# A change to a kernel

A Trainium2 kernel in raw Bass. Each change is traced through the code before it is run; then its result is given, and at the end why.

## The inputs

From the reference program:

~~~python
kernel_name = 'mk_seq_preln_d4_jaxref_r8_8ac91a'
~~~

The reference program's inputs, by name, type and shape:

~~~text
L0_attn_x: float32 [1, 2048, 128]
L0_attn_ln1_g: float32 [128]
L0_attn_ln1_b: float32 [128]
L0_attn_in_proj_w: float32 [128, 512]
L0_attn_conv_w: float32 [256, 1, 4]
L0_attn_conv_b: float32 [256]
L0_attn_x_proj_w: float32 [256, 40]
L0_attn_dt_proj_w: float32 [8, 256]
L0_attn_dt_proj_b: float32 [256]
L0_attn_A_log: float32 [256, 16]
L0_attn_D: float32 [256]
L0_attn_out_proj_w: float32 [256, 128]
L0_attn_ln2_g: float32 [128]
L0_attn_ln2_b: float32 [128]
L0_attn_ffn_w1: float32 [128, 512]
L0_attn_ffn_b1: float32 [512]
L0_attn_ffn_w2: float32 [512, 128]
L0_attn_ffn_b2: float32 [128]
L0_ffn_gate_w: float32 [128, 8]
L0_ffn_gate_b: float32 [8]
L0_ffn_w1: float32 [8, 128, 512]
L0_ffn_b1: float32 [8, 512]
L0_ffn_w2: float32 [8, 512, 128]
L0_ffn_b2: float32 [8, 128]
L1_attn_Wq: float32 [128, 128]
L1_attn_bq: float32 [128]
L1_attn_Wk: float32 [128, 128]
L1_attn_bk: float32 [128]
L1_attn_Wv: float32 [128, 128]
L1_attn_bv: float32 [128]
L1_attn_gamma: float32 [1]
L1_ffn_router_w: float32 [8, 128]
L1_ffn_w_gate: float32 [8, 128, 512]
L1_ffn_w_up: float32 [8, 128, 512]
L1_ffn_w_down: float32 [8, 512, 128]
L2_attn_Wq: float32 [128, 128]
L2_attn_bq: float32 [128]
L2_attn_Wk: float32 [128, 128]
L2_attn_bk: float32 [128]
L2_attn_Wv: float32 [128, 128]
L2_attn_bv: float32 [128]
L2_attn_Wo: float32 [128, 128]
L2_attn_bo: float32 [128]
L2_ffn_gate_w: float32 [128, 8]
L2_ffn_gate_b: float32 [8]
L2_ffn_w1: float32 [8, 128, 128]
L2_ffn_b1: float32 [8, 128]
L2_ffn_w2: float32 [8, 128, 128]
L2_ffn_b2: float32 [8, 128]
L2_ffn_w3: float32 [8, 128, 128]
L2_ffn_b3: float32 [8, 128]
L3_attn_w_qkv: float32 [128, 384]
L3_attn_w_o: float32 [128, 128]
L3_ffn_w1_w: float32 [512, 128]
L3_ffn_w1_s: float32 [512]
L3_ffn_w2_w: float32 [512, 128]
L3_ffn_w2_s: float32 [512]
L3_ffn_h1_w: float32 [512, 512]
L3_ffn_h1_s: float32 [512]
L3_ffn_h2_w: float32 [512, 512]
L3_ffn_h2_s: float32 [512]
L3_ffn_w3_w: float32 [128, 512]
L3_ffn_w3_s: float32 [128]
~~~

## The kernel

This version passes the check below. Parts that the changes do not touch are left out, as marked.

~~~python
from contextlib import ExitStack
import concourse.bass as bass
from concourse import mybir
F32 = mybir.dt.float32
BF16 = mybir.dt.bfloat16
U32 = mybir.dt.uint32
ALU = mybir.AluOpType
ACT = mybir.ActivationFunctionType
AX = mybir.AxisListType
ENGINE = mybir.EngineType
EVERY_ENGINE = [ENGINE.PE, ENGINE.Activation, ENGINE.Pool, ENGINE.DVE, ENGINE.SP]
P = 128
CT = 4
CW = CT * P
EPS = 1e-5
MASKED = -1.0e30
EXP_IS_ZERO = 104.0
PARTS = ("mamba", "moe0", "linear", "moe1", "decay", "deep", "window", "ffn3")
class Core:
    def __init__(self, nc, ctx, t):
        self.nc, self.ctx, self.t = nc, ctx, t
        self.N = t["x"].shape[0]
        self.T = self.N // P
        self.C = self.T // CT
        self.E = t["moe0_gate_w"].shape[1]
        self.L = 0
        self.bank = [ctx.enter_context(nc.psum_tensor(f"bank{i}", [P, 512], F32)) for i in range(8)]
        self.X = self.sb("X", [P, self.T, P])
        self.xnT = self.sb("xnT", [P, self.N])
        self.Q = 0
        self.sweeps = [range(0, CT), range(CT, self.T)]
        self.stats = self.sb("stats", [P, self.T, 6])
        self.meanvar = self.sb("meanvar", [P, self.T, 2])
        self.veps = self.sb("veps", [P, self.T])
        self.rstd = self.sb("rstd", [P, self.T])
        self.xn = self.sb("xn", [P, 2, CT, P])
# ... lines 37 to 39 left out
        self.mhalf = self.sb("mhalf", [P, 32])
# ... lines 41 to 43 left out
        self.ln_st = self.sem("ln_st")
        self.ln_mv = self.sem("ln_mv")
        self.ln_ve = self.sem("ln_ve")
        self.ln_rs = self.sem("ln_rs")
        self.ln_xn = self.sem("ln_xn")
        self.ln_tr = self.sem("ln_tr")
        self.ln_ev = self.sem("ln_ev")
        ROWS = (self.E * self.T + self.E) * P
# ... lines 52 to 56 left out
        self.step = self.sb("step", [P, max(self.T, self.E + 2 * self.T)])
# ... lines 58 to 66 left out
    def fill(self, sp):
        sp.wait_ge(self.made_blank, 1)
        E, REGION = self.E, self.REGION
        for n in ("moe0", "moe1"):
            for e in range(E):
                rows = self.slots[n][e * REGION:(e + 1) * REGION].rearrange("(b p) r -> p b r", p=P)
                sp.dma_start(rows, self.blank[:, e, None, :].to_broadcast([P, REGION // P, self.ROW])).then_inc(self.filled, 16)
            rows = self.slots[n][E * REGION:].rearrange("(b p) r -> p b r", p=P)
            sp.dma_start(rows, self.blank[:, E:2 * E, :]).then_inc(self.filled, 16)
    def sb(self, name, shape, dt=F32, ctx=None):
        return (ctx or self.ctx).enter_context(self.nc.sbuf_tensor(name, shape, dt))
    def sem(self, name):
        handle = self.nc.alloc_semaphore(name=name)
        self.part_sems.append(handle)
        return handle
    def end_part(self):
        self.nc.clear_and_free_semaphores(self.part_sems)
        self.nc.all_engine_barrier()
        self.part_sems = []
# ... lines 86 to 123 stand in the diff
        behind = 0 if bank is not None else 1
        if L > behind:
            pe.wait_ge(self.ln_ev, L - behind)
        dst = self.norm_bank(L) if bank is None else bank
        for i in range(CT):
            last = pe.transpose(dst[:, i * P:(i + 1) * P], self.xn[:, L % 2, i, :] if kept is None else kept[:, i, 0:P],
                                self.ident[:])
        last.then_inc(self.ln_tr, 1)
    def norm_bank(self, L):
        return self.bank[6 + L % 2]
    def norm_scalar(self, L, dst):
        self.nc.scalar.wait_ge(self.ln_tr, L + 1)
        self.nc.scalar.activation(dst, self.norm_bank(L)[:], ACT.Copy).then_inc(self.ln_ev, 1)
    def end_norm(self):
        self.L += self.C
        self.Q += len(self.sweeps)
def mamba(k):
    nc, t, N, C, T = k.nc, k.t, k.N, k.C, k.T
# ... lines 142 to 144 left out
    R = t["dt_proj_w"].shape[0]
# ... lines 146 to 148 left out
    BC = 2 * NS
    assert H == 2 and BC == 32 and R <= 32
    bank = k.bank
# ... lines 152 to 158 left out
    with tmp:
# ... lines 160 to 169 left out
        A = sb("A", [P, H, NS])
# ... lines 171 to 195 left out
        c_zero, c_id, c_more, c_warm = (k.sem("c_" + n) for n in ("zeroed", "ident", "more", "warm"))
        m_z, m_sel, m_xp = k.sem("m_zeroed"), k.sem("m_sel"), k.sem("m_xp4")
        s_st, s_mv, s_ve, s_rs, s_xn, s_tr, s_tev, s_xo = (
            k.sem("m_" + n) for n in ("stats", "meanvar", "veps", "rstd", "xn", "turned", "xT", "xo"))
        s_cw, s_tw, s_in, s_xc, s_z, s_zev = (k.sem("m_" + n) for n in ("taps_spread", "taps_w", "taps", "xc", "z", "sz"))
# ... lines 201 to 208 left out
        with nc.Block() as block:
# ... lines 210 to 234 left out
            def _(pool):
# ... lines 236 to 241 left out
                g.affine_select(out=k.ident[:], in_=k.ident[:], compare_op=ALU.not_equal, fill=1.0, base=0,
                                pattern=[[-1, P]], channel_multiplier=1).then_inc(c_id, 1)
# ... lines 244 to 452 left out
                def take_turned(c):
                    act.wait_ge(s_tr, c + 1)
                    nc.scalar.activation(xpad[:, PAD + c * CW:PAD + (c + 1) * CW], bank[7][:], ACT.Identity, bias=b1[:],
                                         scale=g1[:]).then_inc(s_tev, 1)
# ... lines 457 to 536 left out
            def _(sp):
                k.fill(sp)
            @block.tensor
            def _(pe):
                def spread(u):
                    c, n = divmod(u, NS)
                    wait(pe, q_dBx, u)
                    nc.tensor.matmul(b_bank[:], sel[:, n, :], BC3[:, cols(c)], start=True, stop=True).then_inc(q_b, 1)
                    wait(pe, q_cs, u)
                    if n == 4:
                        wait(pe, o_x1, c)
                    nc.tensor.matmul(c_bank[:], sel[:, NS + n, :], BC3[:, cols(c)], start=True, stop=True)\
                        .then_inc(q_c, 1)
# ... lines 550 to 630 left out
                def take_turned(c):
                    act.wait_ge(f_tr, c + 1)
                    nc.scalar.activation(k.xnT[:, cols(c)], b_bank[:], ACT.Identity, bias=b2[:], scale=g2[:])\
                        .then_inc(f_tev, 1)
# ... lines 635 to 755 left out
        last = nc.vector.max(top[:, i, :], src[:, i, :])
# ... lines 757 to 759 left out
        last = nc.vector.max_index(ti[:, i, :], top[:, i, :], src[:, i, :])
# ... lines 761 to 763 left out
def experts(k, name, gated):
    nc, t, C, T, E = k.nc, k.t, k.C, k.T, k.E
    L0, bank, pre = k.L, k.bank, name
# ... lines 767 to 769 left out
    NT = 2 * T + E - 1
# ... lines 771 to 774 left out
    sem = lambda n: k.sem(f"{name}_{n}")
# ... lines 776 to 795 left out
        place = [sb(f"place{j}", [P, T, E]) for j in range(2)]
        slotf = sb("slotf", [P, 2, T])
        slot = sb("slot", [P, 2 * T], U32)
        over, tiles, ends = sb("over", [P, E, T]), sb("tiles", [P, E]), sb("ends", [P, E])
        past, used = sb("past", [P, NT, E]), sb("used", [P, NT, E])
        who, gone, left, base = (sb(n, [P, NT]) for n in ("who", "gone", "left", "base"))
# ... lines 802 to 827 left out
            def _(sp):
                for dst, src in gates:
                    sp.dma_start(dst, src).then_inc(g_w, 16)
                for dst, src in weights:
                    sp.dma_start(dst, src).then_inc(s_w, 16)
# ... lines 833 to 845 left out
            def _(act):
                for c in range(C):
                    k.norm_scalar(L0 + c, k.xnT[:, c * CW:(c + 1) * CW])
                    tiles = slice(c * CT, (c + 1) * CT)
                    nc.scalar.activation(rows[1][:, tiles, 0:P], rows[0][:, tiles, 0:P], ACT.Copy).then_inc(s_same, 1)
                act.wait_ge(s_v, 2)
                nc.scalar.activation(ex[:], den[:], ACT.Exp).then_inc(g_ex, 1)
# ... lines 853 to 893 left out
                def step(ins):
                    nonlocal n
                    n += 1
                    ins.then_inc(s_v, 1)
                    dve.wait_ge(s_v, n)
# ... lines 899 to 1011 left out
            def _(pool):
                for i in range(NT):
                    pool.wait_ge(s_yw, i + 1)
                    index = xg[:, i % NB, P:P + 1].bitcast(U32)
                    nc.gpsimd.indirect_dma_start(answers, bass.IndirectOffsetOnAxis(index, 0), yw[:, i % NY, :], None)\
                        .then_inc(s_out[i % NY], 16)
# ... lines 1018 to 1124 left out
    nc, t, C, T = k.nc, k.t, k.C, k.T
    L0, bank = k.L, k.bank
# ... lines 1127 to 1129 left out
    sem = lambda n: k.sem("lin_" + n)
# ... lines 1131 to 1142 left out
        lw, s_g, s_p, s_v, s_m, s_h = (sem(n) for n in ("w", "g", "pow", "v", "m", "half"))
# ... lines 1144 to 1147 left out
            def _(sp):
                with nc.allow_non_contiguous_dma(reason="small weights"):
                    for dst, src in ((wqk[:, 0:P], t["lin_wqT"]), (wqk[:, P:2 * P], t["lin_wkT"]), (wv[:], t["lin_wv"]),
                                     (bqk[:, 0:P], t["lin_bq"].rearrange("(o d) -> o d", o=1)),
                                     (bqk[:, P:2 * P], t["lin_bk"].rearrange("(o d) -> o d", o=1)),
                                     (bv[:], t["lin_bv"].rearrange("(d o) -> d o", o=1)),
                                     (gam[:], t["lin_gamma"].partition_broadcast(P))):
                        sp.dma_start(dst, src).then_inc(lw, 16)
            @block.gpsimd
            def _(pool):
                nc.gpsimd.memset(half[:], -0.5).then_inc(s_h, 1)
                k.norm_pool()
                pool.wait_ge(s_h, 1)
                pool.wait_ge(s_v, 2)
                nc.gpsimd.tensor_tensor(nk[:], nk[:], half[:], ALU.pow).then_inc(s_p, 1)
            @block.scalar
            def _(act):
                for c in range(C):
                    k.norm_scalar(L0 + c, k.xnT[:, c * CW:(c + 1) * CW])
                act.wait_ge(s_T, 1)
                nc.scalar.activation(TQ[:], bank[0][:, 0:P], ACT.Copy).then_inc(s_TQ, 1)
# ... lines 1169 to 1249 left out
            def _(pe):
                for c in range(C):
                    if c >= 2:
                        pe.wait_ge(s_x, c - 1)
                    for i in range(CT):
                        dst = bank[c % 2][:, i * P:(i + 1) * P]
                        a = (c * CT + i) * P
                        nc.tensor.matmul(dst, k.xnT[:, a:a + P], M[:], start=True, stop=False)
                        last = nc.tensor.matmul(dst, k.ones[0:1, :], rrow[:], start=False, stop=True)
                    last.then_inc(s_o, 1)
            @block.vector
            def _(dve):
                for c in range(C):
                    dve.wait_ge(s_o, c + 1)
                    xt = k.X[:, c * CT:(c + 1) * CT, :]
                    nc.vector.tensor_tensor(xt, bank[c % 2][:].rearrange("p (i d) -> p i d", i=CT), xt, ALU.add)\
                        .then_inc(s_x, 1)
def deep(k):
    nc, t, C, T, E = k.nc, k.t, k.C, k.T, k.E
    L0, bank = k.L, k.bank
    RING, PROBS, COMB, START = 12, 8, 11, 12
    PARTS3 = 3 * E
    IND = 32
    tmp = ExitStack()
    sb = lambda n, shape, dt=F32: k.sb("deep_" + n, shape, dt, tmp)
    sem = lambda n: k.sem("deep_" + n)
    units = E * C
    with tmp:
# ... lines 1278 to 1296 left out
        s_z, s_sel = sem("zero"), sem("sel")
# ... lines 1298 to 1310 left out
        with nc.Block() as block:
            @block.sync
            def _(sp):
                with nc.allow_non_contiguous_dma(reason="small weights"):
                    for done, loads in ((g_w, ((gw[:], t["deep_gate_w"]),
                                               (gb[:], t["deep_gate_b"].rearrange("(e o) -> e o", o=1)))),
                                        (w_1, ((w1[:], mat("deep_w1")), (c1[:], col("deep_b1")))),
                                        (w_2, ((w2[:], mat("deep_w2")), (c2[:], col("deep_b2")))),
                                        (w_3, ((w3[:], mat("deep_w3")), (c3[:], col("deep_b3"))))):
                        for dst, src in loads:
                            sp.dma_start(dst, src).then_inc(done, 16)
            @block.gpsimd
            def _(pool):
                g = nc.gpsimd
                k.norm_pool()
                g.memset(sel[:], 0.0).then_inc(s_sel, 1)
                g.memset(v3[:], 0.0)
                g.memset(both[:], 0.0).then_inc(s_z, 1)
                for part in range(3):
                    pool.wait_ge(s_sel, part + 1)
                    g.affine_select(out=sel[:], in_=sel[:], compare_op=ALU.not_equal, fill=1.0, base=-E * part,
                                    pattern=[[-1, E], [0, P]], channel_multiplier=1).then_inc(s_sel, 1)
# ... lines 1333 to 1378 left out
                def spread(q):
                    e, c = divmod(q, C)
                    if q == 0:
                        pe.wait_ge(s_sel, 4)
                        pe.wait_ge(s_cte, 2)
                    wait(pe, s_pd, q - 1)
                    nc.tensor.matmul(bank[6 + q % 2][:], sel[:, e, :],
                                     bothT[0:PARTS3, c * CT:(c + 1) * CT, :].rearrange("p i q -> p (i q)"),
                                     start=True, stop=True).then_inc(s_sp, 1)
# ... lines 1388 to 1415 left out
                def take_turned(c):
                    act.wait_ge(k.ln_tr, L0 + c + 1)
                    nc.scalar.activation(k.xnT[:, c * CW:(c + 1) * CW], bank[7][:], ACT.Copy).then_inc(k.ln_ev, 1)
# ... lines 1419 to 1466 left out
            def _(dve):
# ... lines 1468 to 1481 left out
                def step(ins):
                    nonlocal n
                    n += 1
                    ins.then_inc(s_cb, 1)
                    dve.wait_ge(s_cb, n)
                wide = lambda a: a[:, :, None].to_broadcast([P, T, E])
# ... lines 1488 to 1519 left out
                def vstep(ins):
                    nonlocal m
                    m += 1
                    ins.then_inc(s_vs, 1)
                    dve.wait_ge(s_vs, m)
                dve.wait_ge(s_v, units)
                at = lambda a: v3[:, IND + a * E:IND + (a + 1) * E]
# ... lines 1527 to 1539 left out
def softmax_mixer(k, name, windowed):
    nc, t, C, T = k.nc, k.t, k.C, k.T
    bank = k.bank
    HEADS, HD = 16, P // 16
    G = HEADS // 2
    R, RV = 5, 7
    SLOTS = 8
    CONST = 6
    WINDOW = 64
    SCALE = float(HD) ** -0.5
    BW = WINDOW if windowed else P
# ... lines 1551 to 1553 left out
    sem = lambda n: k.sem(f"{name}_{n}")
    with tmp:
        wqkv = sb("wqkv", [P, 3 * P])
        bqkv = None if windowed else sb("bqkv", [P, 3 * P])
        wo = sb("wo", [P, P])
        bo = None if windowed else sb("bo", [P, P])
        MW = HW if windowed else P
        maskf = sb("maskf", [P, 2, MW])
        q_mask = sb("q_mask", [P, 2, MW], BF16)
        k_mask = sb("k_mask", [P, 2, MW], BF16)
        place = None if windowed else sb("place", [P, 2])
# ... lines 1565 to 1569 left out
        qp = [sb(f"qp{i}", [P, HEADS, SLOTS, HD], BF16) for i in range(2)]
        kp = [sb(f"kp{i}", [P, HEADS, SLOTS, HD], BF16) for i in range(2)]
        mp = sb("mp", [P, HEADS, SLOTS, HD], BF16)
        mx = sb("mx", [P, HEADS])
        mleft = sb("mleft", [P, 2, HEADS])
        V = sb("V", [P, RV, HEADS, 32])
        kT = sb("kT", [P, R, G, 2, P], BF16)
# ... lines 1577 to 1583 left out
        square = None if windowed else sb("square", [P, 2, HEADS, HD])
        norm2 = None if windowed else sb("norm2", [P, 2 * HEADS])
        norm2max = None if windowed else sb("norm2max", [P, 2 * HEADS])
        X0 = None if windowed else sb("X0", [P, T, P])
        bf16_bank = lambda b: bank[b][:].bitcast(BF16)
# ... lines 1589 to 1594 stand in the diff
            sem(n) for n in ("s", "mx", "mp", "mt", "q2", "t", "ex", "pv"))
        s_osb, s_t4, s_rec, s_on, s_t1, s_onT, s_pr, s_x, s_nm = (
            sem(n) for n in ("osb", "to_q", "rec", "on", "to_d", "onT", "proj", "x", "norm2"))
        loads = []
        if windowed:
# ... lines 1600 to 1700 stand in the diff
                                               k.identb[:])
                last.then_inc(done, 1)
            def turn_q(pe, y):
                wait(pe, s_raw, min(y + 2, T))
                turn(pe, y, qp, 6, s_tq)
# ... lines 1706 to 1708 left out
            def turn_maxima(pe, y):
                pe.wait_ge(s_mp, 5 * y + 5)
                pe.wait_ge(s_kT, 2 * min(y + 3, T))
                for g in range(G):
                    last = nc.tensor.transpose(bf16_bank(5)[:, g * P:(g + 1) * P],
                                               mp[:, 2 * g:2 * g + 2].rearrange("p h s d -> p (h s d)"), k.identb[:])
                last.then_inc(s_mt, 1)
            def masked(out, mask):
                dst = out[:, 0:2 * HW].rearrange("p (j q) -> p j q", j=2)[:, :, HW - MW:HW]
# ... lines 1718 to 1723 stand in the diff
                out = bank[g % 2]
                masked(out, q_mask)
                both = out[:, 0:2 * HW].rearrange("p (j q) -> p j q", j=2)
                for s, (a, b) in enumerate(((0, BW), (BW, HW))):
                    last = nc.tensor.matmul(both[:, :, a:b], qT[:, y % 3, g, :], kT[:, (y - 1 + s) % R, g, :, P - (b - a):P],
                                            start=False, stop=(s == 1), skip_group_check=True)
# ... lines 1730 to 1735 stand in the diff
                masked(out, k_mask)
                for j in range(2):
                    for s, (a, b) in enumerate(((0, BW), (BW, HW))):
                        last = nc.tensor.matmul(out[:, j * HW + a:j * HW + b], kT[:, (y - 1 + s) % R, g, j, :],
# ... lines 1740 to 1742 left out
            def values(pe, y, m):
# ... lines 1744 to 1746 left out
                pe.wait_ge(s_ex, y * G + 2 * m + 2)
# ... lines 1748 to 1764 left out
            def project(pe, y):
                pe.wait_ge(s_onT, y + 1)
# ... lines 1767 to 1774 stand in the diff
                        if inside(y + 2):
# ... lines 1776 to 1778 left out
                        if w == 1 and before:
# ... lines 1780 to 1790 left out
                        if w == 6 and inside(y + 5):
                            qkv(pe, y + 5)
                        if w == 7 and before:
                            project(pe, y - 1)
            def take_raw(act, y):
                act.wait_ge(s_qkv, y + 1)
# ... lines 1797 to 1802 stand in the diff
                    act.wait_ge(s_raw, y + 1)
# ... lines 1804 to 1806 left out
                wide = lambda a: a[:, :, None, :].to_broadcast([P, HEADS, 3, HD])
                nc.scalar.activation(qp[y % 2][:, :, 2:5, :], wide(qk[:, 0]), ACT.Copy)
# ... lines 1809 to 1814 stand in the diff
                act.wait_ge(s_tq, y + 1)
                wait(act, s_s, G * (y - 2))
# ... lines 1817 to 1822 stand in the diff
                nc.scalar.activation(kT[rows, y % R, :, u, :], bf16_bank(5)[rows, :].rearrange("p (g q) -> p g q", g=G),
                                     ACT.Copy).then_inc(s_kT, 1)
            def weights(act, y, w):
                n = y * G + w
# ... lines 1827 to 1835 stand in the diff
                        if w == 0 and inside(y + 4):
# ... lines 1837 to 1842 left out
                            take_qT(act, y + 3)
# ... lines 1844 to 1849 stand in the diff
                wait(dve, s_sp, 4 * (y - 2) + 1)
                nc.vector.tensor_tensor(raw[:, y % 2, :], bank[6][:, 0:3 * P], bqkv[:], ALU.add).then_inc(s_raw, 1)
            def maximum(dve, y, g):
                dve.wait_ge(s_s, y * G + (g + 1))
                if g == 0:
                    wait(dve, s_mp, 5 * y)
                nc.vector.tensor_reduce(mx[:, 2 * g:2 * g + 2], bank[g % 2][:, 0:2 * HW].rearrange("p (j q) -> p j q", j=2),
# ... lines 1857 to 1862 stand in the diff
                v.tensor_reduce(norm2[:], square[:].rearrange("p a h d -> p (a h) d"), AX.X, ALU.add).then_inc(s_nm, 1)
# ... lines 1864 to 1869 stand in the diff
                v = nc.vector
                v.tensor_copy(at(0), mx[:]).then_inc(s_mp, 1)
                dve.wait_ge(s_mp, 5 * y + 1)
                v.tensor_tensor(mleft[:, 0], mx[:], at(0), ALU.subtract).then_inc(s_mp, 1)
                dve.wait_ge(s_mp, 5 * y + 2)
                v.tensor_copy(at(1), mleft[:, 0]).then_inc(s_mp, 1)
                dve.wait_ge(s_mp, 5 * y + 3)
                v.tensor_tensor(mleft[:, 1], mleft[:, 0], at(1), ALU.subtract).then_inc(s_mp, 1)
                dve.wait_ge(s_mp, 5 * y + 4)
                v.tensor_copy(at(2), mleft[:, 1]).then_inc(s_mp, 1)
            def maxima_onto_q(dve, y):
                dve.wait_ge(s_mt, y + 1)
                wait(dve, s_t, G * (y - 1))
# ... lines 1883 to 1888 left out
            def normalise(dve, y):
# ... lines 1890 to 1892 left out
                nc.vector.reciprocal(rec[:], cols[:, :, HD]).then_inc(s_rec, 1)
# ... lines 1894 to 1899 left out
                nc.vector.tensor_copy(onT[:], bank[7][:, 0:P]).then_inc(s_onT, 1)
# ... lines 1901 to 1911 stand in the diff
                        if w == 1 and before:
                            take_values(dve, y - 1)
                        if w == 3 and before:
# ... lines 1915 to 1927 left out
            def rotate(pool, y):
# ... lines 1929 to 1937 left out
                nc.gpsimd.tensor_tensor(to[:, 0], rot[:, 0], rot[:, 1], ALU.subtract)
                nc.gpsimd.tensor_tensor(to[:, 1], rot[:, 2], rot[:, 3], ALU.add).then_inc(s_rot, 1)
# ... lines 1940 to 1950 stand in the diff
            small, both = sb("small", [P, 2]), sb("both", [1, 4])
            s_f = sem("flag")
            with nc.Block() as block:
# ... lines 1954 to 1968 left out
                def _(pe):
                    pe.wait_ge(s_f, 1)
                    for a in range(2):
                        last = nc.tensor.matmul(bank[0][0:1, a * P:(a + 1) * P], small[:, a:a + 1], k.ident[:],
                                                start=True, stop=True)
                    last.then_inc(s_f, 1)
# ... lines 1975 to 1977 left out
            with nc.If(band_is_enough == 0):
                nc.all_engine_barrier()
                all_keys(k, name, dict(wqkv=wqkv, bqkv=bqkv, wo=wo, qk=raw[:, 0, 0:2 * P], left=left, qp=qp[0], kp=kp[0],
                                       mp=mp, mx=mx, mleft=mleft, V=V[:, 0], ks=kT[:, 0, :, 0, :], qs=qT[:, 0],
                                       q2=q2[:, 0], osb=osb, rec=rec, on=on, onT=onT, X0=X0, pb=pb), tmp)
            nc.all_engine_barrier()
def split_in_parts(k, pool, y, qk, qp, kp, left, s_sp, first=True):
    g = k.nc.gpsimd
    HEADS, HD = qk.shape[2], qk.shape[3]
    count = 5 if first else 4
    wide = lambda a, n: a[:, :, None, :].to_broadcast([P, HEADS, n, HD])
    src = qk
    high, middle, low = (((2, 5, 1), (0, 3, 1)), ((1, 6, 4), (3, 6, 2)), ((0, 1, 1), (4, 5, 1)))
    taken = ((2, 0), (1, 3))
    for n, (qs, ks) in enumerate((high, middle, low)):
# ... lines 1993 to 2001 left out
        g.tensor_tensor(rest[:, 1], src[:, 1], kp[:, :, taken[n][1], :], ALU.subtract).then_inc(s_sp, 1)
        k.wait_alone(pool, s_sp, count * y + 2 * n + count - 3)
        src = rest
def all_keys(k, name, b, tmp):
    nc, T, bank = k.nc, k.T, k.bank
    HEADS, HD = 16, P // 16
    G, ROWS = HEADS // 2, 6 * HD + 4
    unit = lambda n: [2 * (4 * (n // 2) + m) + n % 2 for m in range(4)]
    sb = lambda n, shape, dt=F32: k.sb(f"{name}_all_{n}", shape, dt, tmp)
    sem = lambda n: k.sem(f"{name}_all_{n}")
    kT, qT = sb("kT", [P, T, G * P], BF16), sb("qT", [P, T, G * P], BF16)
    V = sb("V", [P, T, HEADS, HD])
# ... lines 2014 to 2022 left out
    (s_bi, s_xs, s_qkv, s_raw, s_sp, s_kt, s_qt, s_ev, s_ks, s_s, s_tm, s_mx, s_mp, s_mt, s_q2, s_kv, s_t, s_ex, s_pv,
     s_osb, s_t4, s_rec, s_on, s_t1, s_onT, s_pr, s_x) = (
        sem(n) for n in ("bias", "xs", "qkv", "raw", "split", "kt", "qt", "ev", "ks", "s", "tile_max", "mx", "mp", "mt",
                         "q2", "kv", "t", "ex", "pv", "osb", "to_q", "rec", "on", "to_d", "onT", "proj", "x"))
    with nc.Block() as block:
# ... lines 2028 to 2032 left out
                nc.tensor.matmul(dst, xs[:], b["wqkv"][:], start=True, stop=False)
                nc.tensor.matmul(dst, k.ones[0:1, :], b["bqkv"][0:1, :], start=False, stop=True).then_inc(s_qkv, 1)
# ... lines 2035 to 2042 left out
        def _(act):
            copy = lambda dst, src, **kw: nc.scalar.activation(dst, src, ACT.Copy, **kw)
            part = lambda a: bank[6][:, a * P:(a + 1) * P]
            tiles = k.xnT[:].rearrange("p (t q) -> p t q", q=P)
# ... lines 2047 to 2057 left out
        def _(pool):
            g = nc.gpsimd
            n = 0
            def step(ins):
                nonlocal n
                n += 1
                ins.then_inc(s_bi, 1)
                pool.wait_ge(s_bi, n)
            g.memset(zeros[:], 0.0)
            for near, far, sign in ((near_q, far_q, 1), (near_k, far_k, -1)):
                step(g.iota(near[:], pattern=[[0, 4], [sign, P]], base=0, channel_multiplier=-sign,
                            allow_small_or_imprecise_dtypes=True))
# ... lines 2070 to 2188 left out
    nc, t, C = k.nc, k.t, k.C
    L0, bank = k.L, k.bank
# ... lines 2191 to 2194 left out
    sem = lambda n: k.sem("f3_" + n)
# ... lines 2196 to 2205 left out
        lw, s_ab, s_sg, s_a, s_m, s_g, s_y, s_ys, s_x = (
            sem(n) for n in ("w", "ab", "sg", "a", "m", "g", "y", "ys", "x"))
        col = lambda n: t[n].rearrange("(f p) -> p f", p=P)
        mat = lambda n: t[n].rearrange("(f p) o -> p f o", p=P)
        loads = [(w1[:], t["f3_w1"]), (w2[:], t["f3_w2"]), (hw[0][:], mat("f3_h1")), (hw[1][:], mat("f3_h2")),
                 (w3[:], mat("f3_w3")), (sc1[:], col("f3_s1")), (sc2[:], col("f3_s2")), (sch1[:], col("f3_sh1")),
                 (sch2[:], col("f3_sh2")), (s3[:], t["f3_s3"].partition_broadcast(P))]
        with nc.Block() as block:
            @block.sync
            def _(sp):
                with nc.allow_non_contiguous_dma(reason="scale columns"):
                    for dst, src in loads:
                        sp.dma_start(dst, src).then_inc(lw, 16)
            @block.gpsimd
            def _(pool):
                k.norm_pool()
            @block.scalar
            def _(act):
                for c in range(C):
                    k.norm_scalar(L0 + c, k.xnT[:, c * CW:(c + 1) * CW])
            @block.tensor
            def _(pe):
                for c in range(C):
                    k.norm_tensor(L0 + c)
                pe.wait_ge(lw, 16 * len(loads))
            @block.vector
            def _(dve):
                k.norm_vector(L0)
# ... lines 2234 to 2313 left out
        def _(sp):
            sp.dma_start(out.rearrange("(t p) d -> p t d", p=P), k.X[:]).then_inc(k.stored, 16)
            sp.wait_ge(k.stored, 16)
def program(nc, t, out, parts=PARTS):
    with ExitStack() as ctx:
        k = Core(nc, ctx, t)
        for part in parts:
# ... lines 2321 to 2367 left out
def rotary_table(np, n, half, base=10000.0):
# ... lines 2369 to 2389 left out
~~~

## The check

Each version is built for the chip and then run in the instruction-level simulator with its race detector on. The run must end, and the outputs must be finite and agree with the reference within bounds. A version can fail by a data race, a semaphore race, a deadlock, NaN or inf, wrong values, a read of memory that it has not written, or a refusal by the build. The simulator fills memory that was never written with NaN and refuses most reads of bytes that still belong to an earlier tile.

## Change 1, to the kernel above

~~~diff
--- before.py
+++ after.py
@@ -86,38 +86,47 @@
     def wait_alone(self, engine, sem, value):
         engine.wait_ge(sem, value)
         engine.sem_inc(self.passed, 1)
+    def norm_stats(self, h, X=None):
+        v = self.nc.vector
+        X = self.X if X is None else X
+        tiles, done = self.sweeps[h], self.Q + h + 1
+        for i in tiles:
+            last = v.bn_stats(self.stats[:, i, :], X[:, i, :])
+        last.then_inc(self.ln_st, 1)
+        self.wait_alone(v, self.ln_st, done)
+        for i in tiles:
+            last = v.bn_aggr(self.meanvar[:, i, :], self.stats[:, i, :])
+        last.then_inc(self.ln_mv, 1)
+        v.wait_ge(self.ln_mv, done)
+        part = slice(tiles[0], tiles[-1] + 1)
+        v.tensor_scalar(self.veps[:, part], self.meanvar[:, part, 1], EPS, None, ALU.add).then_inc(self.ln_ve, 1)
+    def norm_rows(self, L0, c, X=None, keep=None):
+        v = self.nc.vector
+        X = self.X if X is None else X
+        if c < 2:
+            v.wait_ge(self.ln_rs, self.Q + c + 1)
+        if L0 + c >= 2 and keep is None:
+            v.wait_ge(self.ln_tr, L0 + c - 1)
+        for i in range(CT):
+            n = c * CT + i
+            dst = self.xn[:, (L0 + c) % 2, i, :] if keep is None else keep[:, n, 0:P]
+            last = v.tensor_scalar(dst, X[:, n, :], self.meanvar[:, n, 0:1],
+                                   self.rstd[:, n:n + 1], ALU.subtract, ALU.mult)
+        last.then_inc(self.ln_xn, 1)
     def norm_vector(self, L0, X=None, keep=None):
-        nc, v = self.nc, self.nc.vector
-        X = self.X if X is None else X
-        for h, tiles in enumerate(self.sweeps):
-            done = self.Q + h + 1
-            for i in tiles:
-                last = v.bn_stats(self.stats[:, i, :], X[:, i, :])
-            last.then_inc(self.ln_st, 1)
-            self.wait_alone(v, self.ln_st, done)
-            for i in tiles:
-                last = v.bn_aggr(self.meanvar[:, i, :], self.stats[:, i, :])
-            last.then_inc(self.ln_mv, 1)
-            v.wait_ge(self.ln_mv, done)
-            part = slice(tiles[0], tiles[-1] + 1)
-            v.tensor_scalar(self.veps[:, part], self.meanvar[:, part, 1], EPS, None, ALU.add).then_inc(self.ln_ve, 1)
+        for h in range(len(self.sweeps)):
+            self.norm_stats(h, X)
         for c in range(self.C):
-            if c < 2:
-                v.wait_ge(self.ln_rs, self.Q + c + 1)
-            if L0 + c >= 2 and keep is None:
-                v.wait_ge(self.ln_tr, L0 + c - 1)
-            for i in range(CT):
-                n = c * CT + i
-                dst = self.xn[:, (L0 + c) % 2, i, :] if keep is None else keep[:, n, 0:P]
-                last = v.tensor_scalar(dst, X[:, n, :], self.meanvar[:, n, 0:1],
-                                       self.rstd[:, n:n + 1], ALU.subtract, ALU.mult)
-            last.then_inc(self.ln_xn, 1)
+            self.norm_rows(L0, c, X, keep)
+    def norm_pow(self, h):
+        tiles = self.sweeps[h]
+        part = slice(tiles[0], tiles[-1] + 1)
+        self.nc.gpsimd.tensor_tensor(self.rstd[:, part], self.veps[:, part], self.mhalf[:, part], ALU.pow)\
+            .then_inc(self.ln_rs, 1)
     def norm_pool(self):
-        for h, tiles in enumerate(self.sweeps):
-            part = slice(tiles[0], tiles[-1] + 1)
+        for h in range(len(self.sweeps)):
             self.nc.gpsimd.wait_ge(self.ln_ve, self.Q + h + 1)
-            self.nc.gpsimd.tensor_tensor(self.rstd[:, part], self.veps[:, part], self.mhalf[:, part], ALU.pow)\
-                .then_inc(self.ln_rs, 1)
+            self.norm_pow(h)
     def norm_tensor(self, L, bank=None, kept=None):
         pe = self.nc.tensor
         pe.wait_ge(self.ln_xn, L + 1)
@@ -1589,6 +1598,8 @@
         heads_of = lambda a: a.rearrange("p (h d) -> p h d", d=HD)
         qk_of = lambda i: turned[:] if windowed else raw[:, i % 2, 0:2 * P].rearrange("p (a h d) -> p a h d", a=2, d=HD)
         lw, s_bi, s_z, s_sw = sem("w"), sem("bias"), sem("zero"), sem("scaled")
+        s_kz, s_before, s_qm, s_km, s_place, s_const, s_nb = (
+            sem(n) for n in ("keys_zeroed", "before_first", "q_mask", "k_mask", "place", "constants", "biases"))
         s_qkv, s_raw, s_rot, s_hi, s_V, s_sp, s_tq, s_tk, s_qT, s_kT = (
             sem(n) for n in ("qkv", "raw", "rot", "high", "V", "split", "turn_q", "turn_k", "qT", "kT"))
         s_s, s_mx, s_mp, s_mt, s_q2, s_t, s_ex, s_pv = (
@@ -1600,101 +1611,36 @@
             loads += [(wqkv[:], t[name + "_wqkv"]), (cs[:], t["rotary"].rearrange("(t p) a d -> p t a d", p=P))]
         else:
             spread = lambda n: t[f"{name}_{n}"].partition_broadcast(P)
-            for a, n in enumerate("qkv"):
-                loads += [(wqkv[:, a * P:(a + 1) * P], t[f"{name}_w{n}"]), (bqkv[:, a * P:(a + 1) * P], spread(f"b{n}"))]
+            loads += [(wqkv[:, a * P:(a + 1) * P], t[f"{name}_w{n}"]) for a, n in enumerate("qkv")]
+            loads += [(bqkv[:, a * P:(a + 1) * P], spread(f"b{n}")) for a, n in enumerate("qkv")]
             loads.append((bo[:], spread("bo")))
         loads.append((wo[:], t[name + "_wo"]))
         L0 = k.L
-        with nc.Block() as block:
-            @block.sync
-            def _(sp):
-                for dst, src in loads:
-                    sp.dma_start(dst, src).then_inc(lw, 16)
-            @block.gpsimd
-            def _(pool):
-                n = 0
-                def step(ins):
-                    nonlocal n
-                    n += 1
-                    ins.then_inc(s_bi, 1)
-                    pool.wait_ge(s_bi, n)
-                nc.gpsimd.memset(kT[:], 0.0).then_inc(s_z, 1)
-                k.norm_pool()
-                for dst, sign, parts in ((q_mask, 1, ((BW, BW), (P, 0))), (k_mask, -1, ((BW, P), (P, 0)))):
-                    at = 0
-                    for width, base in (parts if windowed else parts[1:]):
-                        out = maskf[:, :, at:at + width]
-                        at += width
-                        pat = lambda f: [[0, 2], [-f * sign, width]]
-                        step(nc.gpsimd.memset(out, 0.0))
-                        step(nc.gpsimd.affine_select(out=out, in_=out, compare_op=ALU.is_ge, fill=MASKED, base=base,
-                                                     pattern=pat(1), channel_multiplier=sign))
-                        if windowed:
-                            step(nc.gpsimd.affine_select(out=out, in_=out, compare_op=ALU.is_ge, fill=MASKED,
-                                                         base=WINDOW - base, pattern=pat(-1), channel_multiplier=-sign))
-                    step(nc.gpsimd.tensor_copy(dst[:], maskf[:]))
-                pool.wait_ge(s_z, 1)
-                for u in range(2):
-                    before = kT[:, R - 1, :, u, :]
-                    step(nc.gpsimd.affine_select(out=before, in_=before, compare_op=ALU.not_equal, fill=MASKED,
-                                                 base=-(64 * u + CONST * HD + 3), pattern=[[0, G], [0, P]],
-                                                 channel_multiplier=1))
-                if not windowed:
-                    step(nc.gpsimd.iota(place[:, 0:1], pattern=[[0, 1]], base=0, channel_multiplier=1,
-                                        allow_small_or_imprecise_dtypes=True))
-                    step(nc.gpsimd.iota(place[:, 1:2], pattern=[[0, 1]], base=0, channel_multiplier=-1,
-                                        allow_small_or_imprecise_dtypes=True))
-                    pool.wait_ge(s_z, 2)
-                    for i in range(2):
-                        wide = lambda a: a[:, :, None].to_broadcast([P, HEADS, 1])
-                        nc.gpsimd.tensor_copy(qp[i][:, :, CONST, 4:5], wide(place[:, 1:2]))
-                        nc.gpsimd.tensor_copy(kp[i][:, :, CONST, 5:6], wide(place[:, 0:1]))
-            @block.vector
-            def _(dve):
-                v = nc.vector
-                for a in (*qp, *kp, mp, V):
-                    last = v.memset(a[:], 0.0)
-                last.then_inc(s_z, 1)
-                k.norm_vector(L0)
-                if not windowed:
-                    v.memset(norm2max[:], 0.0)
-                    dve.wait_ge(lw, 16 * len(loads))
-                    v.tensor_tensor(X0[:], k.X[:], bo[:, None, :].to_broadcast([P, T, P]), ALU.add)
-                    v.tensor_scalar(bqkv[:, 0:P], bqkv[:, 0:P], SCALE, None, ALU.mult)
-                dve.wait_ge(s_z, 2)
-                v.memset(V[:, :, :, HD], 1.0)
-                for i in range(2):
-                    v.memset(kp[i][:, :, CONST, 0:3], 1.0)
-                    v.memset(qp[i][:, :, CONST, 3], 1.0)
-                    if not windowed:
-                        v.memset(kp[i][:, :, CONST, 4], 1.0)
-                        v.memset(qp[i][:, :, CONST, 5], 1.0)
-                        v.memset(qp[i][:, :, CONST, 6 + i], 1.0)
-                        v.memset(kp[i][:, :, CONST, 7 - i], -float(P))
-            @block.tensor
-            def _(pe):
-                for c in range(C):
-                    k.norm_tensor(L0 + c)
-            @block.scalar
-            def _(act):
-                for c in range(C):
-                    k.norm_scalar(L0 + c, k.xnT[:, c * CW:(c + 1) * CW])
-                act.wait_ge(lw, 16 * len(loads))
-                nc.scalar.activation(wqkv[:, 0:P], wqkv[:, 0:P], ACT.Copy, scale=SCALE)
-        k.end_norm()
         def wait(engine, sem, count):
             if count > 0:
                 engine.wait_ge(sem, count)
         inside = lambda y: 0 <= y < T
         FIRST = -5
         with nc.Block() as block:
+            @block.sync
+            def _(sp):
+                for dst, src in loads:
+                    sp.dma_start(dst, src).then_inc(lw, 16)
             def qkv(pe, y):
+                if y == 0:
+                    pe.wait_ge(lw, 16 * len(loads))
+                    pe.wait_ge(s_sw, 1)
+                pe.wait_ge(k.ln_ev, L0 + y // CT + 1)
                 wait(pe, s_raw, y)
                 wait(pe, s_qT, min(y - 1, T))
                 nc.tensor.matmul(bank[6][:, 0:3 * P], k.xnT[:, y * P:(y + 1) * P], wqkv[:], start=True, stop=True)\
                     .then_inc(s_qkv, 1)
             def turn(pe, y, src, n, done):
                 pe.wait_ge(s_sp, 4 * y + 4)
+                if y < 2:
+                    pe.wait_ge(s_const, 2 * (y + 1))
+                    if not windowed:
+                        pe.wait_ge(s_place, y + 1)
                 for g in range(G):
                     last = nc.tensor.transpose(bf16_bank(n)[:, g * P:(g + 1) * P],
                                                src[y % 2][:, 2 * g:2 * g + 2].rearrange("p h s d -> p (h s d)"),
@@ -1718,6 +1664,11 @@
                 nc.tensor.matmul(dst, k.identb[:], mask[:], start=True, stop=False, skip_group_check=True)
             def first_pass(pe, y, g):
                 if g == 0:
+                    if y == 0:
+                        pe.wait_ge(s_qm, 1)
+                        pe.wait_ge(s_before, 1)
+                    if y < 3:
+                        pe.wait_ge(s_kz, (1, 1, 2)[y])
                     pe.wait_ge(s_qT, y + 1)
                     pe.wait_ge(s_kT, 2 * (y + 1))
                 wait(pe, s_mx, y * G + (g - 1))
@@ -1730,6 +1681,8 @@
                 last.then_inc(s_s, 1)
             def second_pass(pe, y, g):
                 if g == 0:
+                    if y == 0:
+                        pe.wait_ge(s_km, 1)
                     pe.wait_ge(s_q2, y + 1)
                 wait(pe, s_ex, y * G + (g - 1))
                 out = bank[2 + g % 2]
@@ -1767,8 +1720,11 @@
                 nc.tensor.matmul(bank[7][:, P:2 * P], onT[:], wo[:], start=True, stop=True).then_inc(s_pr, 1)
             @block.tensor
             def _(pe):
+                k.norm_tensor(L0, bank[7])
                 for y in range(FIRST, T + 1):
                     here, before = inside(y), inside(y - 1)
+                    if 1 <= y + 4 < C:
+                        k.norm_tensor(L0 + y + 4, bank[7])
                     for w in range(G):
                         if here:
                             second_pass(pe, y, w)
@@ -1797,6 +1753,8 @@
                 wait(act, s_rot, 2 * (y - 2) + 1)
                 nc.scalar.activation(raw[:, y % 2, :], bank[6][:, 0:3 * P], ACT.Copy).then_inc(s_raw, 1)
             def high_parts(act, y):
+                if y < 2:
+                    act.wait_ge(s_z, 2 + y)
                 if windowed:
                     act.wait_ge(s_rot, 2 * y + 2)
                 else:
@@ -1809,6 +1767,8 @@
                 nc.scalar.activation(kp[y % 2][:, :, 0:3, :], wide(qk[:, 1]), ACT.Copy).then_inc(s_hi, 1)
             def take_V(act, y):
                 act.wait_ge(s_raw, y + 1)
+                if y < 3:
+                    act.wait_ge(s_const, (1, 1, 3)[y])
                 wait(act, s_pv, 4 * (y - RV + 2))
                 nc.scalar.activation(V[:, y % RV, :, 0:HD], heads_of(raw[:, y % 2, 2 * P:3 * P]), ACT.Copy).then_inc(s_V, 1)
             def take_qT(act, y):
@@ -1817,6 +1777,10 @@
                 wait(act, s_q2, y - 2)
                 nc.scalar.activation(qT[:, y % 3].rearrange("p g q -> p (g q)"), bf16_bank(6), ACT.Copy).then_inc(s_qT, 1)
             def take_kT(act, y, u):
+                if y == 0:
+                    act.wait_ge(s_kz, 2)
+                if y == R - 1:
+                    act.wait_ge(s_before, 1)
                 act.wait_ge(s_tk, y + 1)
                 wait(act, s_t, G * (y - R + 2))
                 rows = slice(64 * u, 64 * u + 64)
@@ -1827,9 +1791,25 @@
                 wait(act, s_pv, (n - 4) // 2 + 1)
                 act.wait_ge(s_t, n + 1)
                 nc.scalar.activation(pb[:, w % 4, :], bank[2 + w % 2][:, 0:2 * HW], ACT.Exp).then_inc(s_ex, 1)
+            zero = mp[:].rearrange("p h s d -> p (h s d)")[:, 0:P]
+            def zero_keys(act, a, b):
+                nc.scalar.activation(kT[:, a:b].rearrange("p r g u q -> p (r g u) q"),
+                                     zero[:, None, :].to_broadcast([P, (b - a) * G * 2, P]), ACT.Copy).then_inc(s_kz, 1)
+            def take_turned(act, c):
+                act.wait_ge(k.ln_tr, L0 + c + 1)
+                nc.scalar.activation(k.xnT[:, c * CW:(c + 1) * CW], bank[7][:], ACT.Copy).then_inc(k.ln_ev, 1)
             @block.scalar
             def _(act):
+                act.wait_ge(s_z, 1)
+                zero_keys(act, 0, 2)
+                take_turned(act, 0)
+                act.wait_ge(lw, 16 * len(loads))
+                nc.scalar.activation(wqkv[:, 0:P], wqkv[:, 0:P], ACT.Copy, scale=SCALE).then_inc(s_sw, 1)
                 for y in range(FIRST, T):
+                    if 1 <= y + 4 < C:
+                        take_turned(act, y + 4)
+                    if y == FIRST:
+                        zero_keys(act, 2, R - 1)
                     for w in range(G):
                         if inside(y):
                             weights(act, y, w)
@@ -1844,6 +1824,8 @@
                         if w == 7 and windowed and inside(y + 5):
                             take_raw(act, y + 5)
             def add_bias(dve, y):
+                if y == 0:
+                    dve.wait_ge(s_nb, 1)
                 dve.wait_ge(s_qkv, y + 1)
                 wait(dve, s_hi, y - 1)
                 wait(dve, s_V, y - 1)
@@ -1857,6 +1839,8 @@
                                         AX.X, ALU.max, negate=True).then_inc(s_mx, 1)
             def lengths(dve, y):
                 v = nc.vector
+                if y == 0:
+                    dve.wait_ge(s_nb, 1)
                 dve.wait_ge(s_raw, y + 1)
                 v.tensor_tensor(square[:], qk_of(y), qk_of(y), ALU.mult).then_inc(s_nm, 1)
                 dve.wait_ge(s_nm, 3 * y + 1)
@@ -1864,6 +1848,9 @@
                 dve.wait_ge(s_nm, 3 * y + 2)
                 v.tensor_tensor(norm2max[:], norm2[:], norm2max[:], ALU.max).then_inc(s_nm, 1)
             def split_maxima(dve, y):
+                if y == 0:
+                    dve.wait_ge(s_z, 1)
+                    dve.wait_ge(s_kz, 2)
                 dve.wait_ge(s_mx, y * G + G)
                 wait(dve, s_mt, y)
                 at = lambda n: mp[:, :, CONST, n]
@@ -1901,11 +1888,56 @@
             def add(dve, y):
                 dve.wait_ge(s_pr, y + 1)
                 base = k.X if windowed else X0
+                if y == 0 and not windowed:
+                    dve.wait_ge(s_nb, 2)
                 nc.vector.tensor_tensor(k.X[:, y, :], bank[7][:, P:2 * P], base[:, y, :], ALU.add).then_inc(s_x, 1)
+            def constant_columns(dve, i):
+                v = nc.vector
+                dve.wait_ge(s_z, 2 + i)
+                v.memset(kp[i][:, :, CONST, 0:3], 1.0)
+                if not windowed:
+                    v.memset(kp[i][:, :, CONST, 4], 1.0)
+                    v.memset(qp[i][:, :, CONST, 5], 1.0)
+                    v.memset(qp[i][:, :, CONST, 6 + i], 1.0)
+                    v.memset(kp[i][:, :, CONST, 7 - i], -float(P))
+                v.memset(qp[i][:, :, CONST, 3], 1.0).then_inc(s_const, 1)
+            def clear(dve, *tiles):
+                for a in tiles:
+                    last = nc.vector.memset(a, 0.0)
+                last.then_inc(s_z, 1)
+            def ones_for_sums(dve, a, b, zeroed):
+                dve.wait_ge(s_z, zeroed)
+                nc.vector.memset(V[:, a:b, :, HD], 1.0)
             @block.vector
             def _(dve):
+                v = nc.vector
+                clear(dve, mp[:])
+                k.norm_stats(0)
+                clear(dve, qp[0][:], kp[0][:])
+                k.norm_rows(L0, 0)
+                clear(dve, qp[1][:], kp[1][:], V[:, 0:2], V[:, RV - 1:RV])
+                ones_for_sums(dve, 0, 2, 3)
+                ones_for_sums(dve, RV - 1, RV, 3)
+                constant_columns(dve, 0)
+                constant_columns(dve, 1)
+                if not windowed:
+                    v.memset(norm2max[:], 0.0)
+                    dve.wait_ge(lw, 16 * len(loads))
+                    v.tensor_scalar(bqkv[:, 0:P], bqkv[:, 0:P], SCALE, None, ALU.mult).then_inc(s_nb, 1)
                 for y in range(FIRST, T + 1):
                     before, bias = inside(y - 1), not windowed and inside(y + 5)
+                    if y == FIRST + 1:
+                        k.norm_stats(1)
+                        clear(dve, V[:, 2:RV - 1])
+                        ones_for_sums(dve, 2, RV - 1, 4)
+                        v.nop().then_inc(s_const, 1)
+                        k.norm_rows(L0, 1)
+                    if y == FIRST + 2:
+                        k.norm_rows(L0, 2)
+                        if not windowed:
+                            v.tensor_tensor(X0[:], k.X[:], bo[:, None, :].to_broadcast([P, T, P]), ALU.add).then_inc(s_nb, 1)
+                    if y == FIRST + 3:
+                        k.norm_rows(L0, 3)
                     for w in range(G):
                         if inside(y + 2):
                             maximum(dve, y + 2, w)
@@ -1940,11 +1972,59 @@
                 pool.wait_ge(s_rot, 2 * y + 2)
             @block.gpsimd
             def _(pool):
+                g = nc.gpsimd
+                n = 0
+                def step(ins):
+                    nonlocal n
+                    n += 1
+                    ins.then_inc(s_bi, 1)
+                    pool.wait_ge(s_bi, n)
+                def before_first_tile():
+                    for u in range(2):
+                        before = kT[:, R - 1, :, u, :]
+                        last = g.affine_select(out=before, in_=before, compare_op=ALU.not_equal, fill=MASKED,
+                                               base=-(64 * u + CONST * HD + 3), pattern=[[0, G], [0, P]],
+                                               channel_multiplier=1)
+                    step(last)
+                    g.nop().then_inc(s_before, 1)
+                def mask(dst, sign, parts, done):
+                    at = 0
+                    for width, base in (parts if windowed else parts[1:]):
+                        out = maskf[:, :, at:at + width]
+                        at += width
+                        pat = lambda f: [[0, 2], [-f * sign, width]]
+                        step(g.memset(out, 0.0))
+                        step(g.affine_select(out=out, in_=out, compare_op=ALU.is_ge, fill=MASKED, base=base,
+                                             pattern=pat(1), channel_multiplier=sign))
+                        if windowed:
+                            step(g.affine_select(out=out, in_=out, compare_op=ALU.is_ge, fill=MASKED,
+                                                 base=WINDOW - base, pattern=pat(-1), channel_multiplier=-sign))
+                    step(g.tensor_copy(dst[:], maskf[:]))
+                    g.nop().then_inc(done, 1)
+                step(g.memset(kT[:, R - 1], 0.0))
+                pool.wait_ge(k.ln_ve, k.Q + 1)
+                k.norm_pow(0)
+                before_first_tile()
+                if not windowed:
+                    for a, sign in ((0, 1), (1, -1)):
+                        step(g.iota(place[:, a:a + 1], pattern=[[0, 1]], base=0, channel_multiplier=sign,
+                                    allow_small_or_imprecise_dtypes=True))
+                    for i in range(2):
+                        pool.wait_ge(s_z, 2 + i)
+                        wide = lambda a: a[:, :, None].to_broadcast([P, HEADS, 1])
+                        g.tensor_copy(qp[i][:, :, CONST, 4:5], wide(place[:, 1:2]))
+                        g.tensor_copy(kp[i][:, :, CONST, 5:6], wide(place[:, 0:1])).then_inc(s_place, 1)
+                mask(q_mask, 1, ((BW, BW), (P, 0)), s_qm)
+                pool.wait_ge(k.ln_ve, k.Q + 2)
+                k.norm_pow(1)
                 for y in range(T):
+                    if y == 1:
+                        mask(k_mask, -1, ((BW, P), (P, 0)), s_km)
                     if windowed:
                         rotate(pool, y)
                     pool.wait_ge(s_hi, y + 1)
                     split_in_parts(k, pool, y, qk_of(y), qp[y % 2], kp[y % 2], left, s_sp, first=False)
+        k.end_norm()
         if not windowed:
             bound = float(((P + 1 - EXP_IS_ZERO) / 2.0) ** 2)
             flag = sb("flag", [1, 1], U32)
~~~

### Trace

1. The hunks, in order.
 - Core: `norm_vector` is split into `norm_stats` and `norm_rows`, and `norm_pool` gains `norm_pow`. They touch stats, meanvar, veps, rstd, xn and the ln_* semaphores.
 - Semaphores: s_kz, s_before, s_qm, s_km, s_place, s_const and s_nb are added.
 - Loads: the list is reordered. The preparatory Block is removed and its work moves into the main Block.
 - PE: `qkv` waits for lw, s_sw and ln_ev. `turn` waits for s_const and s_place. `first_pass` waits for s_qm, s_before and s_kz; `second_pass` waits for s_km. Norm transposes go to bank 7.
 - ACT: `high_parts` waits s_z, `take_V` waits s_const, and `take_kT` waits s_kz and s_before. `zero_keys` writes kT slots 0-3 from mp, and `take_turned` writes xnT.
 - DVE: waits are added in add_bias, lengths, split_maxima and add. constant_columns, clear and ones_for_sums are new, and norm rows sit inside the loop.
 - Pool: before_first_tile, mask, place and pow pieces; the k_mask is built at y == 1. `k.end_norm()` moves behind the Block.

2. Do the norm pieces keep their counts? `norm_stats(0)` waits for ln_st at Q+1 and ln_mv at Q+1, and increments ln_ve. Pool waits `k.ln_ve, k.Q + 1`, then runs `norm_pow(0)`, so ln_rs is Q+1. `norm_rows(L0, 0)` waits for exactly that. For c = 1 the wait is Q+2, given by `norm_pow(1)`, which Pool reaches after q_mask; before it Pool waits only s_z 2 and 3, both incremented by DVE before its loop. Q and L change only after the Block. No cycle forms here.

3. Is bank 7 free for the norm transposes? `k.norm_tensor(L0, bank[7])` has behind = 0 and waits ln_ev at L. PE transposes chunk 1 at y = -3, chunk 2 at -2, chunk 3 at -1. Each waits for ACT to have drained the previous one. The printed other users of bank 7 (`project`, the DVE copy to onT, `add`) serve tiles whose `before` holds, from loop y = 1. DVE issues rows 1, 2, 3 at y = -4, -3, -2, ahead of the PE trips. `qkv(4)` is issued at y = -1 at w == 6 and needs ln_ev L0+2, given by chunk 1. This place is sound.

4. Keys: R = 5. `zero_keys(act, 0, 2)` makes s_kz 1, `zero_keys(act, 2, R - 1)` makes it 2, and Pool clears slot 4 with a step wait. `first_pass` at y = 0 reads slots 4 and 0 (s_before 1, s_kz 1), y = 1 reads 0 and 1, and y = 2 reads 1 and 2 (s_kz 2). `take_kT(0)` waits s_kz 2, which ACT incremented earlier on its own queue. The source mp is read behind `act.wait_ge(s_z, 1)`; the first later write, in `split_maxima(0)`, waits `s_kz, 2`. The mp[:, 0:P] view holds 128 of 16*8*8 = 1024 elements, so it stays in bounds.

5. DVE clears: s_z is 1 after mp, 2 after qp[0] and kp[0], 3 after qp[1], kp[1] and V slots 0, 1, 6, and 4 after V 2..5. `constant_columns(i)` waits 2+i, ones_for_sums waits 3, 3 and 4, and `high_parts(y)` waits 2+y. Every value is reachable and every zeroing precedes the write over it.

6. `v.nop().then_inc(s_const, 1)` stands directly behind the ones memset of V 2..5. The Trainium skill's PSUM page says that a nop's increment is no completion signal. Can this break anything? The nop comes after `dve.wait_ge(s_z, 4)`, so the clear has landed. Only the ones in column HD may still be in flight, and `take_V` writes 0:HD, other bytes. The PE read of column HD for tile 2 waits s_ex, which depends on s_mx from DVE instructions further down the same queue. No conflict is visible. The two Pool nops follow `step`, whose wait covers the instruction in front.

7. How many increments does s_const receive? The name is new, so unchanged lines cannot touch it. Each `constant_columns` call ends in one `v.memset(qp[i][:, :, CONST, 3], 1.0).then_inc(s_const, 1)`; the memsets before it carry none. Calls 0 and 1 give 1 and 2, and the nop at y == FIRST + 1 gives 3. The final value is 3.

8. What do the waiters ask? `take_V` asks (1, 1, 3) for y = 0, 1, 2, all reachable. `turn` asks `pe.wait_ge(s_const, 2 * (y + 1))` for y < 2. At y = 0 that is 2, reached before the loop. At y = 1 it is 4, one above the maximum of 3. The condition has no `windowed` branch, so both mixers carry it.

9. Is `turn` really executed for tile 1? `turn_q(pe, y)` calls `turn(pe, y, qp, 6, s_tq)`, and tile 1's query must be transposed: `take_qT` waits `s_tq, y + 1`, and `first_pass(1)` waits s_qT 2. T is a multiple of CT = 4, and the DVE code does norm_rows for c = 3, so tile 1 exists. PE therefore reaches `wait_ge(s_const, 4)` and stays there.
 Could a later DVE trip add an increment? The DVE loop only has the nop, guarded by `y == FIRST + 1`, which happens once. ACT, Pool and SP never increment s_const. PE stops, then ACT stops at s_tq 2, then DVE at s_s, and Pool at s_hi once buffers run out.

10. Remaining places, briefly.
 - s_place: Pool increments it once per i, and `turn` asks y + 1, which is 1 and 2. Reachable.
 - s_km: Pool builds k_mask at y = 1, after split(0), which needs s_hi 1. PE needs it only at second_pass(0). maskf is reused after the tensor_copy has been waited for by `step`.
 - s_nb: 1 after the bqkv scale, 2 after X0. `add(0)` asks 2, already issued at FIRST + 2. X0 reads k.X before any `add` writes it, since `add(0)` waits for the s_nb increment on X0's instruction.
 - lw: `qkv(0)` waits for all loads and s_sw 1, so the weights are scaled before use.

11. Weighing: the only fault found is the wait for 4 on a semaphore that ends at 3. It holds on every schedule. Steps 3 to 6 and 10 give no race that would be met before it. The first mixer part to run should stop for ever at the transposes of tile 1. The forecast is a deadlock.

Verdict before the run: it deadlocks (chance of passing: 2 in 100).

### Result

The version deadlocked.

~~~text
DeadlockException: Deadlock detected!
simulate(): machine quiescent with 17 timeline(s) still parked — deadlock:
  core 0 I-10177: parked on SemWait { wait: SyncWait { sync_type: semaphore, id: 120, ant_name: Some("decay_constants"), wait_mode: sem_ge_imm, wait_value: Some(4), wait_reg: None }, receive_overhead_ns: 12 }
  core 0 I-12824: parked on SemWait { wait: SyncWait { sync_type: semaphore, id: 129, ant_name: Some("decay_turn_k"), wait_mode: sem_ge_imm, wait_value: Some(2), wait_reg: None }, receive_overhead_ns: 8 }
  core 0 I-13579: parked on SemWait { wait: SyncWait { sync_type: semaphore, id: 132, ant_name: Some("decay_s"), wait_mode: sem_ge_imm, wait_value: Some(3), wait_reg: None }, receive_overhead_ns: 7 }
[cut]
~~~

## Trying a fix

Steps 7 to 9 found it: the message's first line, `decay_constants` parked on wait_value 4, is the wait in `turn` for tile 1. `decay_turn_k` at 2 and `decay_s` at 3 wait behind it. The wait can ask one count per `constant_columns` call.

~~~diff
--- before.py
+++ after.py
@@ -1639,5 +1639,5 @@
                 pe.wait_ge(s_sp, 4 * y + 4)
                 if y < 2:
-                    pe.wait_ge(s_const, 2 * (y + 1))
+                    pe.wait_ge(s_const, y + 1)
                     if not windowed:
                         pe.wait_ge(s_place, y + 1)
~~~

Tile 0 now needs count 1 and tile 1 count 2, each given by the last memset of the matching `constant_columns` call, so the memsets of that buffer precede it on the Vector queue. The values 1, 1, 3 in `take_V` stay right. The wait for tile 0 is weaker than before, but it still covers `qp[0]` and `kp[0]`. What remains is a race or a second fault in later tiles that the stop hid; none is visible in the printed lines. Chance of passing: 88 in 100.

The patched version passed the check.

The pass confirms that the count in `turn` was the stop and that no second fault hid behind it in this check; the patched version was not run on a chip. The patch cures the fault, adds no order and gives up nothing of the change. Two increments per `constant_columns` call would serve too, but then the 3 in `take_V` would have to become 5. That the other two parks wait behind this one rests partly on left-out lines.

## Why change 1 failed

The rule comes from the code: a wait above the total of all increments never ends. The Trainium skill's page on debugging hangs lists unsatisfiable semaphore waits as a cause of hangs, so a chip would hang too (not run).

Before the change no such count existed: the constant columns were written in the preparatory Block, which stood ahead of the Block that holds `turn`.

The trace in hindsight. The forecast was right, and by the true cause. Steps 7 and 8 decided it.

Step 9 has one false detail: "then ACT stops at s_tq 2". The message shows the park on "decay_turn_k" for 2, which is `s_tk` in `take_kT`. The step followed `turn_q`, while the key transposes evidently came first. Their place in the PE loop stands in left-out lines.

The same step's "DVE at s_s" agrees with the printed "decay_s"; its "Pool at s_hi" is not shown by the printed part.

Step 2 says that before `norm_pow(1)` Pool "waits only s_z 2 and 3", which leaves out `pool.wait_ge(k.ln_ve, k.Q + 2)`. DVE meets that wait in `norm_stats(1)` at y == FIRST + 1, inside its loop but ahead of `norm_rows(L0, 1)`, so no cycle forms there.

The patched version keeps the nop doubted in step 6 and passed the simulator, which settles nothing about the chip. That step's order through s_ex and s_mx rested partly on left-out lines.

To carry over. When a change adds a semaphore with a handful of one-time increments, add up every increment and compare the total with the largest value that each wait formula yields over its guarded trips, here `y < 2`.
